# A change to a kernel

A Trainium2 kernel in raw Bass. Each change is traced through the code before it is run; then its result is given, and at the end why.

## The inputs

From the reference program:

~~~python
kernel_name = 'mk_seq_preln_d4_jaxref_r8_a78c78'
~~~

The reference program's inputs, by name, type and shape:

~~~text
L0_attn_x: float32 [16, 256, 128]
L0_attn_Wq: float32 [128, 1024]
L0_attn_Wk: float32 [128, 1024]
L0_attn_Wv: float32 [128, 1024]
L0_attn_Wg: float32 [128, 1024]
L0_attn_Wo: float32 [1024, 128]
L0_attn_w1: float32 [128, 342]
L0_attn_w2: float32 [128, 342]
L0_attn_w3: float32 [342, 128]
L0_attn_g_attn: float32 [128]
L0_attn_g_ffn: float32 [128]
L0_ffn_weight: float32 [128, 128]
L0_ffn_bias: float32 [128]
L1_attn_Wq: float32 [128, 128]
L1_attn_bq: float32 [128]
L1_attn_Wk: float32 [128, 128]
L1_attn_bk: float32 [128]
L1_attn_Wv: float32 [128, 128]
L1_attn_bv: float32 [128]
L1_attn_Wo: float32 [128, 128]
L1_attn_bo: float32 [128]
L1_ffn_wg: float32 [128, 8]
L1_ffn_w1: float32 [8, 128, 512]
L1_ffn_b1: float32 [8, 512]
L1_ffn_w2: float32 [8, 512, 128]
L1_ffn_b2: float32 [8, 128]
L2_attn_Wq: float32 [128, 128]
L2_attn_Wk: float32 [128, 128]
L2_attn_Wv: float32 [128, 128]
L2_attn_Wo: float32 [128, 128]
L2_ffn_ln1_g: float32 [128]
L2_ffn_ln1_b: float32 [128]
L2_ffn_w1: float32 [512, 128]
L2_ffn_b1: float32 [512]
L2_ffn_ln2_g: float32 [512]
L2_ffn_ln2_b: float32 [512]
L2_ffn_w2: float32 [128, 512]
L2_ffn_b2: float32 [128]
L3_attn_ln_gamma: float32 [128]
L3_attn_ln_beta: float32 [128]
L3_attn_W_in: float32 [128, 512]
L3_attn_b_in: float32 [512]
L3_attn_conv_w: float32 [4, 256]
L3_attn_conv_b: float32 [256]
L3_attn_W_x: float32 [256, 96]
L3_attn_W_dt: float32 [64, 256]
L3_attn_b_dt: float32 [256]
L3_attn_A_log: float32 [256, 16]
L3_attn_D: float32 [256]
L3_attn_W_out: float32 [256, 128]
L3_attn_b_out: float32 [128]
L3_ffn_router_w: float32 [128, 8]
L3_ffn_router_b: float32 [8]
L3_ffn_w1: float32 [8, 128, 512]
L3_ffn_b1: float32 [8, 512]
L3_ffn_w2: float32 [8, 512, 128]
L3_ffn_b2: float32 [8, 128]
L3_ffn_ln_g: float32 [128]
L3_ffn_ln_b: float32 [128]
~~~

## The kernel

This version passes the check below. Parts that the changes do not touch are left out, as marked.

~~~python
from contextlib import ExitStack
import concourse.bass as bass
import numpy as np
from concourse import mybir
F32 = mybir.dt.float32
BF16 = mybir.dt.bfloat16
I32 = mybir.dt.int32
U32 = mybir.dt.uint32
ALU = mybir.AluOpType
ACT = mybir.ActivationFunctionType
AXX = mybir.AxisListType.X
ds = bass.ds
P = 128
SEQ = 256
NSEQ = 16
# ... lines 16 to 191 left out
def gla(nc, g):
# ... lines 193 to 225 left out
    def first(s):
        return isinstance(s, int) and s == 0
# ... lines 228 to 238 left out
    def no_result(s):
        return isinstance(s, int) and s < LAG
# ... lines 241 to 474 left out
    def in_steps(eng, body, end):
# ... lines 476 to 480 left out
        with eng.Fori(0, (NSEQ - 1 - LAG) // 2) as i:
# ... lines 482 to 491 left out
    def items_of(nxt, step):
        if isinstance(nxt, int) and nxt == NSEQ:
            return {0: ("y",), 4: ("y",)}.get(step, ())
        return PLAN[step]
    def result_of(nxt, step):
        return NSEQ + 1 if step and isinstance(nxt, int) and nxt == NSEQ else nxt
    def pe_body(pe, s, k, nxt, step):
        if s is not None:
            pe_project(pe, s, k, step)
        for item in items_of(nxt, step):
            if isinstance(nxt, int) and nxt == NSEQ and step:
# ... lines 503 to 518 left out
    def act_body(act, s, k, nxt, step):
        if s is not None:
            act_exponentials(act, s, step)
        if step == LOG_STEP and not (isinstance(nxt, int) and nxt == NSEQ):
# ... lines 523 to 530 left out
    def dve_body(dve, s, k, nxt, step):
# ... lines 532 to 534 left out
        if step == 0 and not (isinstance(nxt, int) and nxt == NSEQ):
            dve_tokens(dve, nxt)
        for n, item in enumerate(items):
# ... lines 538 to 540 left out
            if isinstance(nxt, int) and nxt == NSEQ and step:
# ... lines 542 to 551 left out
        if isinstance(s, int) and s == 1 and step == 5:
# ... lines 553 to 559 left out
    with nc.Block() as block:
# ... lines 561 to 574 left out
        def _(pool):
# ... lines 576 to 606 left out
            with pool.Fori(0, NSEQ // 2 - 1) as i:
# ... lines 608 to 617 left out
def swiglu(nc, g):
# ... lines 619 to 638 left out
    def known(s):
        return isinstance(s, int)
# ... lines 641 to 776 left out
    with nc.Block() as block:
# ... lines 778 to 783 left out
        def _(dve):
# ... lines 785 to 790 left out
            with dve.Fori(1, NSEQ // 2 - 1) as i:
# ... lines 792 to 800 left out
        def _(pool):
            for s in U:
                pool_rs(pool, s, s)
            with pool.Fori(1, NSEQ // 2) as i:
# ... lines 805 to 807 left out
        def _(act):
# ... lines 809 to 812 left out
            with act.Fori(1, NSEQ // 2 - 1) as i:
# ... lines 814 to 819 left out
        def _(pe):
# ... lines 821 to 825 left out
            with pe.Fori(1, NSEQ // 2 - 1) as i:
# ... lines 827 to 840 left out
                    wait_apart(self.eng, apart, self.sems[u], self.i * self.per + self.n)
                else:
                    self.eng.wait_ge(self.sems[u], self.i * self.per + self.n)
            f(u).then_inc(self.sems[u], 1)
        self.n += 1
    def close(self):
        assert self.n == self.per, (self.n, self.per)
def normalised(dve, g, out, s, scale):
    for h in range(2):
        ins = dve.tensor_scalar(out[:, h, :], g.x[:, ds(s * (2 * P) + h * P, P)], mean_of(g, s * 2 + h),
                                scale_of(scale, s * 2 + h), ALU.subtract, ALU.mult)
    return ins
MX_STEPS = 13
MX_READ = 5
MX_EXP = 0x7F800000
MX_EVEN = 1.5 * 2.0 ** 21
MX_ODD = MX_EVEN + 0.25
def mx_quantise(chain, x, out, amax, sc, back, y, p, w, v, n):
    dve = chain.eng
    width = 32 * n
    def blocks(ap):
        return ap.rearrange("p (b k) -> p b k", k=32)
    def wide(ap):
        return ap.unsqueeze(2).broadcast_to([P, n, 32])
    def cols(ap):
        return ap[:, 0:width]
    chain.step(lambda u: dve.tensor_reduce(amax[u][:, 0:n], blocks(x[u]), AXX, ALU.max, apply_absolute_value=True))
    chain.step(lambda u: dve.tensor_scalar(sc[u][:, 0:n], amax[u][:, 0:n], float(np.float32(1 / 7.5)) / 8, 1e-30 / 8,
                                           ALU.mult, ALU.max))
    chain.step(lambda u: dve.tensor_scalar(back[u][:, 0:n], sc[u][:, 0:n], 0.5, None, ALU.mult))
    chain.step(lambda u: dve.reciprocal(amax[u][:, 0:n], sc[u][:, 0:n]))
    chain.step(lambda u: dve.tensor_tensor(blocks(cols(y[u])), blocks(x[u]), wide(amax[u][:, 0:n]), ALU.mult))
    chain.step(lambda u: dve.tensor_scalar(cols(p[u]).bitcast(I32), cols(y[u]).bitcast(I32), MX_EXP, None,
                                           ALU.bitwise_and))
    chain.step(lambda u: dve.tensor_scalar(cols(p[u]), cols(p[u]), 8.0, None, ALU.max))
    chain.step(lambda u: dve.tensor_scalar(cols(w[u]).bitcast(I32), cols(p[u]).bitcast(I32), MX_EXP, None,
                                           ALU.bitwise_xor))
    chain.step(lambda u: dve.tensor_tensor(cols(w[u]), cols(y[u]), cols(w[u]), ALU.mult))
    chain.step(lambda u: dve.tensor_scalar(cols(v[u]), cols(w[u]), MX_ODD, -0.25, ALU.add, ALU.add))
    chain.step(lambda u: dve.scalar_tensor_tensor(out=cols(v[u]), in0=cols(w[u]), scalar=MX_EVEN, in1=cols(v[u]),
                                                  op0=ALU.add, op1=ALU.min))
    chain.step(lambda u: dve.scalar_tensor_tensor(out=cols(v[u]), in0=cols(v[u]), scalar=-MX_EVEN, in1=cols(p[u]),
                                                  op0=ALU.add, op1=ALU.mult))
    chain.step(lambda u: dve.tensor_tensor(blocks(out[u]), blocks(cols(v[u])), wide(back[u][:, 0:n]), ALU.mult))
def mx_linear(nc, g):
    sb, sig = Space(nc, "mx"), Signals(nc, "mx")
    U = range(2)
    fin = Finish(g, sb, sig)
    var = sb("var", [P, NTILE])
    nmr = sb("nmr", [P, NTILE])
    xn = [sb(f"xn{u}", [P, 2, P]) for u in U]
    xd = [sb(f"xd{u}", [P, 2, P]) for u in U]
    y, p, w, v = [[sb(f"{name}{u}", [P, 2 * P]) for u in U] for name in "ypwv"]
    amax, sc, back = [[sb(f"{name}{u}", [P, 8]) for u in U] for name in ("amax", "sc", "back")]
    xT = [sb(f"xT{u}", [P, SEQ]) for u in U]
    wd, wT = sb("wd", [P, P]), sb("wT", [P, P])
    var_ready, rs_ready, nmr_ready = sig("var"), sig("rs"), sig("nmr")
    wq_steps, wT_psum, wT_ready = sig("wq"), sig("wTp"), sig("wT")
    steps, xn_ready, xT_psum, xT_ready, o_psum, x_ready = (
        sig("steps", 2), sig("xn", 2), sig("xTp", 2), sig("xT", 2), sig("op", 2), sig("x", 2))
    T = [g.pb[2 * u] for u in U]
    O = [g.pb[2 * u + 1] for u in U]
    early = slice(0, 4)
    later = slice(4, NTILE)
    with nc.Block() as block:
        @block.vector
        def _(dve):
            moments = g.mv[:, :].rearrange("p (t k) -> p t k", k=2)
            dve.tensor_scalar(var[:, :], moments[:, :, 1], LN_EPS, None, ALU.add).then_inc(var_ready, 1)
            dve.wait_ge(rs_ready, 1)
            dve.scalar_tensor_tensor(out=nmr[:, early], in0=moments[:, early, 0], scalar=-1.0, in1=g.rs[:, early],
                                     op0=ALU.mult, op1=ALU.mult).then_inc(nmr_ready, 1)
            ch = Chain(dve, [wq_steps], 0, MX_STEPS, items=(0,))
            mx_quantise(ch, [g.mx_w[:, :]], [wd[:, :]], amax, sc, back, y, p, w, v, 4)
            ch.close()
            dve.wait_ge(rs_ready, 2)
            dve.scalar_tensor_tensor(out=nmr[:, later], in0=moments[:, later, 0], scalar=-1.0, in1=g.rs[:, later],
                                     op0=ALU.mult, op1=ALU.mult).then_inc(nmr_ready, 1)
            dve.wait_ge(wq_steps, MX_STEPS)
            x_in = [xn[u][:, :, :].rearrange("p a b -> p (a b)") for u in U]
            x_out = [xd[u][:, :, :].rearrange("p a b -> p (a b)") for u in U]
            def quantised(i):
                for u in U:
                    if not isinstance(i, int):
                        dve.wait_ge(xT_psum[u], i)
                    dve.wait_ge(xn_ready[u], i + 1)
                ch = Chain(dve, steps, i, MX_STEPS)
                mx_quantise(ch, x_in, x_out, amax, sc, back, y, p, w, v, 8)
                ch.close()
            def finished(i):
# ... lines 931 to 939 stand in the diff
            pool.wait_ge(var_ready, 1)
            for part in (early, later):
                pool.tensor_tensor(g.rs[:, part], var[:, part], g.neg_half[:, part], ALU.pow).then_inc(rs_ready, 1)
        @block.scalar
        def _(act):
            def normalised_rows(i):
                for u in U:
                    s = i * 2 + u
                    if not isinstance(i, int) or i:
                        act.wait_ge(steps[u], (i - 1) * MX_STEPS + MX_READ)
                    for h in range(2):
                        ins = act.activation(xn[u][:, h, :], g.x[:, ds(s * (2 * P) + h * P, P)], ACT.Identity,
                                             bias=scale_of(nmr, s * 2 + h), scale=scale_of(g.rs, s * 2 + h))
                    ins.then_inc(xn_ready[u], 1)
            def transposed(i):
                for u in U:
                    act.wait_ge(xT_psum[u], i + 1)
                    act.activation(xT[u][:, :], T[u][:, 0:256], ACT.Copy).then_inc(xT_ready[u], 1)
            def added(i):
                for u in U:
                    s = i * 2 + u
                    act.wait_ge(o_psum[u], i + 1)
                    act.activation(g.x[:, seq_cols(s)], O[u][:, 0:256], ACT.Copy).then_inc(x_ready[u], 1)
            act.wait_ge(nmr_ready, 1)
            normalised_rows(0)
            act.wait_ge(wT_psum, 1)
            act.activation(wT[:, :], T[0][:, 0:P], ACT.Copy).then_inc(wT_ready, 1)
            act.wait_ge(nmr_ready, 2)
            normalised_rows(1)
            transposed(0)
            added(0)
            with act.Fori(1, NSEQ // 2 - 1) as i:
                normalised_rows(i + 1)
                transposed(i)
                added(i)
            transposed(NSEQ // 2 - 1)
            added(NSEQ // 2 - 1)
        @block.tensor
        def _(pe):
            pe.wait_ge(wq_steps, MX_STEPS)
            pe.transpose(T[0][:, 0:P], wd[:, :], g.ident[:, :]).then_inc(wT_psum, 1)
            pe.wait_ge(wT_ready, 1)
            def product(i):
                for u in U:
                    pe.wait_ge(steps[u], i * MX_STEPS + MX_STEPS)
                    for h in range(2):
                        ins = pe.transpose(T[u][:, h * P:(h + 1) * P], xd[u][:, h, :], g.ident[:, :])
                    ins.then_inc(xT_psum[u], 1)
                for u in U:
                    s = i * 2 + u
                    if not isinstance(i, int) or i:
                        pe.wait_ge(x_ready[u], i)
                    pe.wait_ge(xT_ready[u], i + 1)
                    for h in range(2):
                        o = O[u][:, h * P:(h + 1) * P]
                        pe.matmul(o, xT[u][:, h * P:(h + 1) * P], wT[:, :], start=True, stop=False)
                        pe.matmul(o, g.ident[:, :], g.x[:, ds(s * (2 * P) + h * P, P)], start=False, stop=False)
                        ins = pe.matmul(o, g.ones[0:1, :], g.mx_b[:, :], start=False, stop=True)
                    ins.then_inc(o_psum[u], 1)
            product(0)
            with pe.Fori(1, NSEQ // 2) as i:
                product(i)
    sb.close()
    sig.close()
def causal_attention(nc, g):
    sb, sig = Space(nc, "ca"), Signals(nc, "ca")
    U = range(2)
    QS = float(P) ** -0.5
    var, nmr = sb("var", [P, NTILE]), sb("nmr", [P, NTILE])
    bqs, bv, bo = sb("bqs", [P, 1]), sb("bv", [P, 1]), sb("bo", [P, P])
    xn = [sb(f"xn{u}", [P, 2, P]) for u in U]
    xT, q, k, v, cT, z = [[sb(f"{name}{u}", [P, SEQ]) for u in U] for name in ("xT", "q", "k", "v", "cT", "z")]
    sm, pT = [[sb(f"{name}{u}", [P, 3 * P]) for u in U] for name in ("sm", "pT")]
    mx, sums, rinv = [[sb(f"{name}{u}", [P, 2]) for u in U] for name in ("mx", "sums", "rinv")]
    fst, fmv = [sb(f"fst{u}", [P, 2, 6]) for u in U], [sb(f"fmv{u}", [P, 4]) for u in U]
    names = ["var", "rs", "nmr", "bq", "bvp", "bv", "bop", "bo", "xn", "xTp", "xT", "qkp", "vp", "qk", "v", "sp", "sm", "mx",
             "nmx", "p", "rinv", "pTp", "pT", "cp", "cT", "op", "z", "x", "fst", "fmv"]
    (var_ready, rs_ready, nmr_ready, bq_ready, bv_psum, bv_ready, bo_psum, bo_ready, xn_ready, xT_psum, xT_ready, qk_psum, v_psum,
     qk_ready, v_ready, s_psum, sm_ready, mx_ready, nmx_ready, p_ready, rinv_ready, pT_psum, pT_ready, c_psum, cT_ready,
     o_psum, z_ready, x_ready, fst_ready, fmv_ready) = [sig(n) for n in names]
# ... lines 1020 to 1022 left out
    def over(s, n):
        return not isinstance(s, int) or s >= n
# ... lines 1025 to 1194 left out
    def steps(eng, step, ends):
        step(eng, 0, 0, back=False)
        step(eng, 1, 1)
        with eng.Fori(1, NSEQ // 2 - 2) as i:
# ... lines 1199 to 1944 left out
def rope_attention(nc, g):
# ... lines 1946 to 1980 left out
    def first(s):
        return isinstance(s, int) and s == 0
# ... lines 1983 to 2124 left out
    def dve_tokens(dve, n):
        if isinstance(n, int) and n in (0, 2):
# ... lines 2127 to 2249 left out
    def turns(eng, start, body, end):
        start(eng)
        body(eng, 0, 0, True, True, True)
        with eng.Fori(0, (NSEQ - 4) // 3) as i:
# ... lines 2254 to 2258 left out
    with nc.Block() as block:
# ... lines 2260 to 2288 left out
        def _(pool):
# ... lines 2290 to 2304 left out
            with pool.Fori(1, NSEQ) as n:
# ... lines 2306 to 2314 left out
def ternary_mlp(nc, g):
# ... lines 2316 to 2345 left out
    def over(s, n):
        return not isinstance(s, int) or s >= n
# ... lines 2348 to 2536 left out
    with nc.Block() as block:
        @block.vector
        def _(dve):
# ... lines 2540 to 2563 left out
            with dve.Fori(1, NSEQ // 2) as i:
# ... lines 2565 to 2567 left out
        def _(pool):
# ... lines 2569 to 2574 left out
            with pool.Fori(1, NSEQ // 2 - 1) as i:
# ... lines 2576 to 2580 left out
        def _(act):
# ... lines 2582 to 2593 left out
            with act.Fori(1, NSEQ // 2 - 2) as i:
# ... lines 2595 to 2599 left out
        def _(pe):
# ... lines 2601 to 2608 left out
            with pe.Fori(1, NSEQ // 2 - 1) as i:
# ... lines 2610 to 2617 left out
def mamba(nc, g):
# ... lines 2619 to 2670 left out
    def first(s):
        return isinstance(s, int) and s == 0
# ... lines 2673 to 2875 left out
    def by_act(n):
        return n % RH == RH - 1
    PER_POOL, PER_ACT = NS - NS // RH, NS // RH
    def pool_inputs(pool, s, k, n):
        if n == 0:
            pool.wait_ge(duT_ready, s + 1)
        if s or n >= RH:
            pool.wait_ge(dbu_psum, s * NS + n - RH + 1)
        for h in range(2):
            ins = pool.tensor_scalar(w[n % RH][:, h, :], duT[k][:, h, :], bT[k][:, h, n:n + 1], None, ALU.mult)
        ins.then_inc(w_ready, 1)
    def act_inputs(act, s, k, n):
        act.wait_ge(duT_ready, s + 1)
        if n >= RH or not first(s):
            act.wait_ge(dbu_psum, s * NS + (n - RH + 1))
        for h in range(2):
            ins = act.activation(w[n % RH][:, h, :], duT[k][:, h, :], ACT.Copy, scale=bT[k][:, h, n:n + 1])
        ins.then_inc(wa_ready, 1)
    def pool_gate(pool, s, k):
        pool.wait_ge(er_ready, s + 1)
        if s >= 2:
            pool.wait_ge(yg_ready, s - 1)
        pool.tensor_tensor(gr[k][:, :, :], e2[:, :, :], rs[:, :, :], ALU.mult).then_inc(gp_ready, 1)
        pool.wait_ge(gp_ready, s + 1)
        pool.tensor_tensor(gr[k][:, :, :], gr[k][:, :, :], rs[:, :, :], ALU.add).then_inc(gr_ready, 1)
    def pool_finish(pool, s, k):
        pool.wait_ge(yy_ready, s + 1)
        pool.wait_ge(gr_ready, s + 1)
        pool.tensor_tensor(yy[:, :, :], yy[:, :, :], gr[k][:, :, :], ALU.mult).then_inc(yg_ready, 1)
    def pe_inputs(pe, s, n):
        if by_act(n):
            pe.wait_ge(wa_ready, s * PER_ACT + (n // RH + 1))
        else:
            pe.wait_ge(w_ready, s * PER_POOL + (n - n // RH + 1))
        if n >= 2 or not first(s):
            pe.wait_ge(hs_ready, s * NS + (n - 1))
        for c in range(ND):
            for h in range(2):
                ins = pe.transpose(DB[n % 2][:, c * 256 + h * P:c * 256 + (h + 1) * P],
                                   w[n % RH][:, h, c * P:(c + 1) * P], g.ident[:, :])
        ins.then_inc(dbu_psum, 1)
    def pe_broadcast(pe, s, k, grp):
        if grp == 0:
            pe.wait_ge(bc_ready, s + 1)
        for j in range(2):
            col = 2 * grp + j
            ins = pe.matmul(RC[grp % 2][:, j * 256:(j + 1) * 256], sel[:, col:col + 1].broadcast_to([P, P]),
                            bc[k][:, :], start=True, stop=True)
        ins.then_inc(bc_psum, 1)
    def pe_sum(pe, s, grp):
        pe.wait_ge(hc_ready, s * (NS // 2) + (grp + 1))
        if grp == 0 and not first(s):
            pe.wait_ge(yT_ready, s)
        for j in range(2):
            n = 2 * grp + j
            for h in range(2):
                for c in range(ND):
                    at = h * DI + c * P
                    ins = pe.matmul(YB[:, at:at + P], hc[grp % 2][:, j, c, h * P:(h + 1) * P], g.ident[:, :],
                                    start=(n == 0 and at == 0), stop=(n == NS - 1 and at == 3 * P), is_transpose=True)
        ins.then_inc(y_psum, 1)
    def pe_channels(pe, s):
        pe.wait_ge(yT_ready, s + 1)
        if not (isinstance(s, int) and s == NSEQ - 1):
            pe.wait_ge(r_ready, s + 2)
        for c in range(ND):
            for h in range(2):
                ins = pe.transpose(RB[:, c * SEQ + h * P:c * SEQ + (h + 1) * P], yT[:, h, c * P:(c + 1) * P], g.ident[:, :])
        ins.then_inc(yb_psum, 1)
    def act_result(act, s):
        act.wait_ge(y_psum, s * (NS // 2) + NS // 2)
        if not first(s):
            act.wait_ge(yb_psum, s)
        act.activation(yT[:, :, :], YB[:, :].rearrange("p (h d) -> p h d", h=2), ACT.Copy).then_inc(yT_ready, 1)
    def pe_out(pe, s, k):
        pe.wait_ge(yg_ready, s + 1)
        for h in range(2):
            o = RB[:, h * P:(h + 1) * P]
            for c in range(ND):
                pe.matmul(o, yy[:, c, h * P:(h + 1) * P], g.W_out[:, c, :], start=(c == 0), stop=False)
# ... lines 2956 to 2964 stand in the diff
            start(eng)
            body(eng, 0, 0, 1)
            with eng.Fori(0, NSEQ // 2 - 1) as i:
                body(eng, i * 2 + 1, 1, i * 2 + 2)
                body(eng, i * 2 + 2, 0, i * 2 + 3)
            body(eng, NSEQ - 1, 1, None)
            end(eng)
        return run
    def dve_start(dve):
        for stage in (4, 5, 7, 6):
            dve_prepare(dve, 0, 0, stage)
        dve_norm(dve, 1)
    def dve_body(dve, s, k, nxt):
        for n in range(NS):
            dve_scan(dve, s, n)
            if n == FINISH and not first(s):
                dve_finish(dve, s - 1, 1 - k)
            if n % 2 == 0 and n:
                dve_read(dve, s, n // 2 - 1)
            elif n == 0 and not first(s):
                dve_read(dve, s - 1, NS // 2 - 1)
            if not first(s):
                if n == RESIDUAL:
                    dve_residual(dve, s - 1)
                if n == RESIDUAL + 1:
                    dve_stats(dve, s - 1)
                if n == RESIDUAL + 2:
                    dve_mean(dve, s - 1)
                if n == RESIDUAL + 3:
                    dve_keep(dve, s - 1)
            if nxt is not None and n in DVE_WHEN:
                for stage in DVE_WHEN[n]:
                    dve_prepare(dve, nxt, 1 - k, stage)
    def dve_end(dve):
        dve_read(dve, NSEQ - 1, NS // 2 - 1)
        dve_finish(dve, NSEQ - 1, 1)
        dve_residual(dve, NSEQ - 1)
        dve_stats(dve, NSEQ - 1)
        dve_mean(dve, NSEQ - 1)
        dve_keep(dve, NSEQ - 1)
    def act_start(act):
        act.wait_ge(scales_ready, 1)
        act_tokens(act, 0)
        for stage in (0, 1, 2, 4, 5, 6, 8, 9):
            act_prepare(act, 0, 0, stage)
        for n in range(AHEAD):
            act_decay(act, 0, 0, n)
        act_inputs(act, 0, 0, RH - 1)
        act.wait_ge(scales_ready, 2)
    def act_body(act, s, k, nxt):
        for n in range(NS):
            if n == 0 and nxt is not None:
                act_tokens(act, nxt)
            if n + AHEAD < NS:
                act_decay(act, s, k, n + AHEAD)
            elif nxt is not None:
                act_decay(act, nxt, 1 - k, n + AHEAD - NS)
            if n == IN_PLACE and not first(s):
                act_residual(act, s - 1)
            if n == 1 and not first(s):
                act_result(act, s - 1)
            if by_act(n) and n + RH < NS:
                act_inputs(act, s, k, n + RH)
            elif by_act(n) and nxt is not None:
                act_inputs(act, nxt, 1 - k, n + RH - NS)
            if nxt is not None and n in ACT_WHEN:
                for stage in ACT_WHEN[n]:
                    act_prepare(act, nxt, 1 - k, stage)
    def act_end(act):
        act_result(act, NSEQ - 1)
        act_residual(act, NSEQ - 1)
    def pe_start(pe):
        for stage in (0, 1, 2, 4, 5, 7, 9, 6):
            pe_prepare(pe, 0, 0, stage)
        for grp in range(2):
            pe_broadcast(pe, 0, 0, grp)
        for n in range(2):
            pe_inputs(pe, 0, n)
    def pe_body(pe, s, k, nxt):
        for n in range(NS):
# ... lines 3045 to 3061 left out
            if nxt is not None and n in PE_WHEN:
                for stage in PE_WHEN[n]:
# ... lines 3064 to 3296 left out
~~~

## The check

Each version is built for the chip and then run in the instruction-level simulator with its race detector on. The run must end, and the outputs must be finite and agree with the reference within bounds. A version can fail by a data race, a semaphore race, a deadlock, NaN or inf, wrong values, a read of memory that it has not written, or a refusal by the build. The simulator fills memory that was never written with NaN and refuses most reads of bytes that still belong to an earlier tile.

## Change 1, to the kernel above

~~~diff
--- before.py
+++ after.py
@@ -931,9 +931,11 @@
                 for u in U:
                     fin.vector(dve, u, i, i * 2 + u, x_ready[u])
             quantised(0)
-            with dve.Fori(0, NSEQ // 2 - 1) as i:
-                quantised(i + 1)
+            quantised(1)
+            with dve.Fori(0, NSEQ // 2 - 2) as i:
+                quantised(i + 2)
                 finished(i)
+            finished(NSEQ // 2 - 2)
             finished(NSEQ // 2 - 1)
         @block.gpsimd
         def _(pool):
@@ -2956,9 +2958,9 @@
             ins = pe.matmul(o, g.ones[0:1, :], g.b_out[:, :], start=False, stop=True)
         ins.then_inc(o_psum, 1)
     AHEAD = 4
-    DVE_WHEN = {6: (4,), 8: (5,), 9: (7,), 10: (6,)}
-    ACT_WHEN = {1: (0,), 3: (1, 2), 7: (4,), 8: (5,), 9: (6,), 11: (8, 9)}
-    PE_WHEN = {0: (0,), 1: (1,), 2: (2,), 6: (4,), 7: (5,), 8: (7,), 10: (9,), 11: (6,)}
+    DVE_WHEN = {6: (4,), 8: (5,), 9: (7,), 11: (6,)}
+    ACT_WHEN = {1: (0,), 3: (1, 2), 7: (4,), 8: (5,), 9: (6,), 11: (9,), 12: (8,)}
+    PE_WHEN = {0: (0,), 1: (1,), 2: (2,), 6: (4,), 7: (5,), 8: (7,), 10: (9,), 12: (6,)}
     IN_PLACE, BACK, FINISH, POOL_GATE, POOL_FINISH, OUT, RESIDUAL = 0, 2, 4, 4, 7, 7, 9
     def turns(start, body, end):
         def run(eng):
~~~

### Trace

1. Hunks in order.
 - Hunk 1, `mx_linear`, vector queue: `quantised(1)` is peeled out. The loop becomes `Fori(0, 6)` running `quantised(i + 2)` then `finished(i)`, followed by `finished(6)` and `finished(7)`. It touches `xn`, `xd`, the scratch tiles `y p w v amax sc back`, and the semaphores `steps`, `xn_ready`, `xT_psum`, `x_ready`.
 - Hunk 2, `mamba`: DVE stage 6 moves from n=10 to 11. ACT `11: (8, 9)` becomes `11: (9,), 12: (8,)`. PE stage 6 moves from 11 to 12.

2. Coverage. Before: quantised 0, then 1..7 in the loop; finished 0..6, then 7. After: quantised 0, 1, then 2..7; finished 0..5, 6, 7. Each index runs once and in rising order, so no item is lost or doubled.

3. Does the added lookahead deadlock? `quantised(2)` waits `xT_psum[u] >= 2` and `xn_ready[u] >= 3`. ACT runs `normalised_rows(0)`, `normalised_rows(1)`, `transposed(0)`, `added(0)`, then `normalised_rows(2)`, which waits `steps >= 1*13+5 = 18`; `quantised(1)` takes steps to 26. PE in `product(1)` waits `steps >= 26`, and transposes after `product(0)`, which needs `xT_ready >= 1`. In a middle trip, `quantised(5)` waits `xT_psum >= 5`, raised by `product(4)` after steps reach 65. In the last trip, `quantised(7)` waits `xT_psum >= 7`, from `product(6)`. None of these printed waits needs `finished`, so no cycle appears. The body of `fin.vector` is left out.

4. Does `quantised(1)` keep the guards it had inside the loop? The helper says `if not isinstance(i, int): dve.wait_ge(xT_psum[u], i)`. Formerly `i + 1` came from a `Fori` register expression, so its first trip waited `xT_psum[u] >= 1`. Now the argument is the Python int 1, the test is false, and this wait is not emitted. Only `dve.wait_ge(xn_ready[u], 2)` and the chain's own waits remain.

5. What did the missing wait protect? The last chain step writes `out[u]`, which is `xd[u]`: `dve.tensor_tensor(blocks(out[u]), ..., wide(back[u][:, 0:n]), ALU.mult)`. There is one `xd` per u, not one per i. PE reads it in `product(0)`: `pe.wait_ge(steps[u], 13)`, then `pe.transpose(T[u][...], xd[u][:, h, :], ...)` twice, with the second raising `xT_psum[u]` to 1. So step 13 of `quantised(1)`, which takes `steps[u]` from 25 to 26, rewrites the bytes that `product(0)` reads.

6. Might another path imply that read finished? Through `xn_ready[u] >= 2`: ACT's `normalised_rows(1)` waits `steps[u] >= 0*13+5 = 5` and `nmr_ready >= 2`. It stands ahead of `transposed(0)`, the first ACT place that waits `xT_psum`. The earlier `act.wait_ge(wT_psum, 1)` concerns only the transpose of `wd`, which PE issues before `product(0)`. So `xn_ready = 2` carries nothing about the `xd` read. Through the chain: its waits are on `steps[u]`, which DVE raises itself. Through `finished(0)`: it would follow `x_ready`, but it comes after both `quantised(1)` and `quantised(2)`. No path remains. The overview in the Trainium skill (Trainium Architecture — The Big Picture) says engines run independent streams synchronised only by semaphores, so the twelve intervening DVE steps are delay, not order.

7. Other tiles in the peeled trip. `xn[u]` is rewritten by ACT after step 5 of the earlier trip, whose reads end at that step; this closes by `MX_READ`. The scratch tiles are used by DVE only, and the chain steps between them. `xT[u]` and `T[u]` are touched by PE and ACT, whose code is unchanged. `quantised(2)` onward still has a register argument and waits `xT_psum >= 2`, so the fault is limited to the write of index 1.

8. Hunk 2. ACT now runs stage 9 before stage 8, although `act_start` keeps 8 before 9. PE stage 9 stays at n=10 and stage 6 follows at 12; DVE stage 6 moves to 11. The bodies of `act_prepare`, `pe_prepare` and `dve_prepare` are left out, so whether the swap is safe cannot be settled here. All three moved stages are still reached, since keys 11 and 12 are looked up for n up to NS-1, though NS itself is unprinted.

9. Weighing. The unordered pair in `mx_linear` is certain from printed lines: PE reading `xd[u]` in `product(0)` against DVE overwriting it at step 26, with the `xT_psum >= 1` wait dropped by the `isinstance` test. Counts, coverage and liveness in that function otherwise hold. The `mamba` reordering is only a possible second fault. The forecast is that the race detector reports a data race on `xd`.

Verdict before the run: it fails with a data race (chance of passing: 4 in 100).

### Result

The version failed with a data race.

~~~text
RaceCondition: Single-core race (core 0)
WRITE(mx_xd0) without proper synchronization with prior op READ(mx_xd0) which is PE instruction #4098, but this WRITE is only synchronized with PE instructions through #4097.
Prior Instruction I-5277 :  PE Matmult wait:S[mx_steps0]>=13 out=[dt.float32@bank_set:[[4096, 128], [1, 128]]] in=[dt.float32@ident_set:[[128, 128], [1, 128]], dt.float32@mx_xd0_set:[[256, 128], [1, 128]]] start_tensor_calc=True stop_tensor_calc=True is_transpose=True tile_size=(128, 128) tile_position=(0, 0) 
Current Instruction I-4935 : DVE TensorTensor wait:S[mx_steps0]>=25 out=[dt.float32@mx_xd0_set:[[256, 128], [1, 256]]] in=[dt.float32@mx_v0_set:[[256, 128], [1, 256]], dt.float32@mx_back0_set:[[8, 128], [1, 8], [0, 32]]] op=AluOpType.mult  update:S[mx_steps0]++1
  Fi
~~~

## Trying a fix

Steps 4 and 5 found it: prior PE #4098 (I-5277, `mx_steps0` >= 13) reads `mx_xd0` in `product(0)`; current DVE I-4935, waiting for 25, overwrites it. The message is cut after that. The guard must emit the wait for 1 but still skip index 0.

~~~diff
--- before.py
+++ after.py
@@ -922,5 +922,5 @@
             def quantised(i):
                 for u in U:
-                    if not isinstance(i, int):
+                    if not isinstance(i, int) or i:
                         dve.wait_ge(xT_psum[u], i)
                     dve.wait_ge(xn_ready[u], i + 1)
~~~

`quantised(1)` now waits for `xT_psum[u] >= 1`, raised after both transposes read `xd[u]`. `product(0)` needs only 13 steps and `wT_ready`, both reachable without `quantised(1)`, so no cycle arises. The looped indices keep their waits and no space is added. The remaining risk is the unprinted `fin.vector` and, more so, the `mamba` stages: ACT 9 before 8 may hide an ordering fault or a deadlock. Chance of passing: 77 in 100.

The patched version passed the check.

The pass confirms that `or i` closes the race and that nothing which the check can find hid behind it; the patched version was not run on a chip. The patch cures the fault and keeps the peel, and the wait again stands before the whole chain of index 1. "`product(0)` needs only 13 steps and `wT_ready`" fits its transposes; its matmuls also wait for `xT_ready[u]`. The `mamba` hunk was not tested alone.

## Why change 1 failed

The overview in the Trainium skill gives the deciding rule: engines are ordered only by semaphores. Before the change index 1 was a register expression inside `Fori`, so the guard let the wait for `xT_psum[u]` through. A chip is exposed too: a late PE would transpose overwritten values. How often that happens was not run.

The trace in hindsight. The forecast of a data race on `xd` was right, and by the real cause. Step 4 decided it, and steps 5 and 6 hold: the one named the tile and the count of 26, the other showed that `xn_ready` brings no order after the `xd` read. The counts 18, 26 and 65 and the waits of `quantised(5)` and `quantised(7)` in step 3 hold when recounted. Step 3 left `fin.vector` open, and step 8 rested on left-out stage bodies and an unprinted `NS`. The patched version keeps both the peeled lookahead and the `mamba` reordering, and its pass shows no deadlock and no second fault in the simulator; it does not prove the `mamba` hunk by itself.

To carry over. When an iteration is peeled out of a `Fori` into a call with a Python int, evaluate every `isinstance(i, int)` guard for that index and list the waits that vanish. Then find whether any remaining wait orders the last reader of each reused tile.
